# A change to a kernel

A Trainium2 kernel in raw Bass. Each change is traced through the code before it is run; then its result is given, and at the end why.

## The inputs

From the reference program:

~~~python
kernel_name = 'mk_lm_tower_d2_tok_ids256_r4_27cbf0'
~~~

The reference program's inputs, by name, type and shape:

~~~text
x: int32 [64, 256]
L0_tok_emb_2: float32 [125000, 64]
L0_tok_emb_3: float32 [125000, 64]
L0_tok_emb_4: float32 [125000, 64]
L0_attn_gamma: float32 [64]
L0_attn_beta: float32 [64]
L0_attn_Wq: float32 [64, 256]
L0_attn_Wk: float32 [64, 256]
L0_attn_Wv: float32 [64, 256]
L0_attn_Wg: float32 [64, 256]
L0_attn_bg: float32 [256]
L0_attn_Wo: float32 [256, 64]
L0_attn_bo: float32 [64]
L0_ffn_ln1_w: float32 [64]
L0_ffn_ln2_w: float32 [64]
L0_ffn_wq: float32 [64, 64]
L0_ffn_wk: float32 [32, 64]
L0_ffn_wv: float32 [32, 64]
L0_ffn_wo: float32 [64, 64]
L0_ffn_router_w: float32 [8, 64]
L0_ffn_w1: float32 [8, 170, 64]
L0_ffn_w2: float32 [8, 64, 170]
L0_ffn_w3: float32 [8, 170, 64]
L1_attn_W_in: float32 [64, 256]
L1_attn_conv_k: float32 [4, 128]
L1_attn_conv_b: float32 [128]
L1_attn_W_x: float32 [128, 144]
L1_attn_W_dt: float32 [16, 128]
L1_attn_b_dt: float32 [128]
L1_attn_A_log: float32 [128, 64]
L1_attn_D_param: float32 [128]
L1_attn_W_out: float32 [128, 64]
L1_ffn_Wr: float32 [64, 64]
L1_ffn_br: float32 [64]
L1_ffn_W1: float32 [64, 64, 128]
L1_ffn_b1: float32 [64, 128]
L1_ffn_W2: float32 [64, 128, 64]
L1_ffn_b2: float32 [64, 64]
~~~

## The kernel

This version passes the check below. Parts that the changes do not touch are left out, as marked.

~~~python
import math
from contextlib import ExitStack
import concourse.bass as bass
from concourse import mybir
F32 = mybir.dt.float32
BF16 = mybir.dt.bfloat16
I32 = mybir.dt.int32
U32 = mybir.dt.uint32
ALU = mybir.AluOpType
ACT = mybir.ActivationFunctionType
AX_X = mybir.AxisListType.X
P = 128
SEQ, LEN, D = 64, 256, 64
TILES = SEQ * LEN // P
VOCAB, PRIME = 125000, 31
LN_EPS, RMS_EPS = 1e-5, 1e-6
class Kit:
# ... lines 18 to 23 left out
    def sb(self, ctx, name, shape, dt=F32):
        return ctx.enter_context(self.nc.sbuf_tensor(name, shape, dt))
    def ps(self, ctx, name, shape, dt=F32):
        return ctx.enter_context(self.nc.psum_tensor(name, shape, dt))
# ... lines 28 to 31 left out
    def block(self, ctx, last=False):
# ... lines 33 to 39 left out
            def _(sp):
                for handle in done[0::5]:
                    sp.sem_clear(handle)
            @block.gpsimd
            def _(pool):
                for handle in done[1::5]:
                    pool.sem_clear(handle)
            @block.scalar
            def _(act):
                for handle in done[2::5]:
                    act.sem_clear(handle)
            @block.vector
            def _(dve):
                for handle in done[3::5]:
                    dve.sem_clear(handle)
            @block.tensor
            def _(pe):
                for handle in done[4::5]:
                    pe.sem_clear(handle)
    def hold(self, eng, sem, value):
        eng.wait_ge(sem, value)
        eng.sem_inc(self.held, 1)
def bcast(ap, n):
    return ap.unsqueeze(2).to_broadcast([ap.shape[0], ap.shape[1], n])
def embed_and_logits(nc, kit, a, H, YT, LOGITS):
    G = 8
    STEPS = TILES // G
    with ExitStack() as c:
        sb = lambda n, s, d=F32: kit.sb(c, n, s, d)
# ... lines 69 to 74 left out
        rows = sb("rows", [P, 3, TILES], U32)
# ... lines 76 to 83 left out
        ident = sb("ident1", [P, P])
# ... lines 85 to 92 left out
        tok_in, w_in, rows_ready, cleared = sem("tok_in"), sem("w_in"), sem("rows_ready"), sem("cleared")
# ... lines 94 to 97 left out
        block = kit.block(c)
        @block.sync
        def _(sp):
            sp.wait_ge(zero_ready, 1)
            sp.dma_start(tok_i[0:64, 4:260], a["x"]).then_inc(tok_in, 16)
            sp.dma_start(tok_i[64:128, 3:259], a["x"]).then_inc(tok_in, 16)
            sp.dma_start(ident[:], a["ident"]).then_inc(w_in, 16)
            sp.dma_start(wqk[:], a["attn_wqk"]).then_inc(w_in, 16)
            sp.dma_start(gb[:], a["attn_gb"]).then_inc(w_in, 16)
# ... lines 107 to 236 left out
def row_softmax(nc, kit, a, LOGITS, MIX):
    scale = 1.0 / (32 ** 0.5) / (LEN ** 0.5)
    with ExitStack() as c:
        sb = lambda n, s, d=F32: kit.sb(c, n, s, d)
        sem = lambda n: kit.sem(c, n)
        ident = sb("ident2", [P, P])
# ... lines 243 to 246 left out
        w_in, lmax, expd, twice_ready, t_done = sem("w_in2"), sem("lmax"), sem("expd"), sem("twice_ready"), sem("t_done2")
        block = kit.block(c)
        @block.sync
        def _(sp):
            sp.dma_start(ident[:], a["ident"]).then_inc(w_in, 16)
# ... lines 252 to 270 left out
        def _(act):
            act.wait_ge(lmax, 1)
            act.activation(prob[:], prob[:], ACT.Exp, scale=scale).then_inc(expd, 1)
        @block.tensor
        def _(pe):
            pe.wait_ge(w_in, 16)
            pe.wait_ge(twice_ready, 1)
            for p in range(4):
                tr = pe.transpose(ps_t[:, p, :], twice[:, p, :, :].rearrange("p k s -> p (k s)"), ident[:])
            tr.then_inc(t_done, 1)
def row_attention_out(nc, kit, a, H, YT, MIX, h1):
    N = TILES // 2
    with ExitStack() as c:
        sb = lambda n, s, d=F32: kit.sb(c, n, s, d)
        sem = lambda n: kit.sem(c, n)
        ident = sb("ident3", [P, P])
# ... lines 287 to 300 left out
        w_in, yt_ready, vg_done, v_out, gz_out, sig = (sem(n) for n in ("w_in3", "yt_ready3", "vg_done", "v_out", "gz_out", "sig"))
        o_done, og_out, t_done, ogt_out, h_done, h_out, stored = (sem(n) for n in ("o_done", "og_out", "t_done3", "ogt_out", "h_done", "h_out", "stored3"))
        block = kit.block(c)
        @block.sync
        def _(sp):
            for dst, src in ((ident[:], a["ident"]), (wvg[:], a["attn_wvg"]), (wo[:], a["attn_wo"]),
                             (bg[:], a["attn_bg"].to_broadcast([P, 256])), (bo[:], a["attn_bo"].to_broadcast([P, D]))):
                sp.dma_start(dst, src).then_inc(w_in, 16)
            with sp.Fori(0, N // 2) as i:
                kit.hold(sp, h_out, i * 2 + 2)
                for l2 in range(2):
                    sp.dma_start(h1.rearrange("s (lp l2) d -> l2 s lp d", l2=2)[l2][:, bass.ds(i * 4, 4), :],
                                 H[64 * l2:64 * l2 + 64, bass.ds(i * 4, 4), :]).then_inc(stored, 16)
            sp.wait_ge(stored, 16 * N)
        @block.gpsimd
        def _(pool):
            with pool.Fori(0, N // 2) as i:
                for b in range(2):
                    kit.hold(pool, vg_done, i * 2 + b + 1)
                    pool.tensor_copy(yt[:, b, :], YT[:, bass.ds(i * 2 + b, 1), :].rearrange("p a t -> p (a t)")).then_inc(yt_ready, 1)
        @block.scalar
        def _(act):
# ... lines 323 to 328 left out
            def turned(i, b):
                kit.hold(act, t_done, i * 2 + b + 1)
                act.activation(ogt[:, b].rearrange("p l k t -> p (l k t)"), ps_t[:].rearrange("p l k t -> p (l k t)"), ACT.Copy).then_inc(ogt_out, 1)
# ... lines 332 to 345 left out
        def _(dve):
# ... lines 347 to 351 left out
            def gated(i, b):
# ... lines 353 to 373 left out
        def _(pe):
# ... lines 375 to 394 left out
            def out_rows(i, b):
                kit.hold(pe, ogt_out, i * 2 + b + 1)
                for l in range(2):
                    for k in range(2):
                        mm = pe.matmul(ps_h[:, 2 * b + l, :], ogt[:, b, l, k, :], wo[:, k, :], start=(k == 0), stop=(k == 1))
                mm.then_inc(h_done, 1)
# ... lines 401 to 430 left out
def causal_attention(nc, kit, a, h1, H, X2):
    with ExitStack() as c:
        sb = lambda n, s, d=F32: kit.sb(c, n, s, d)
        sem = lambda n: kit.sem(c, n)
        ident = sb("ident4", [P, P])
        identb = sb("identb4", [P, P], BF16)
# ... lines 437 to 471 left out
        block = kit.block(c)
# ... lines 473 to 482 left out
        def _(sp):
            for dst, src in ((ident[:], a["ident"]), (maskf[:], a["causal"]), (wqkv[:], a["ffn_wqkv"]), (wo[:], a["ffn_wo"]),
                             (ln1[:], a["ffn_ln1"]), (rope[:], a["rope"])):
                sp.dma_start(dst, src).then_inc(s["w_in"], 16)
            with sp.Fori(0, SEQ) as n:
                kit.hold(sp, s["rows_in"], n * 16 + 16)
                sp.dma_start(H[:, bass.ds(n * 2, 2), :], h1.rearrange("s (two p) d -> p (s two) d", p=P)[:, bass.ds(n * 2, 2), :]).then_inc(s["rows_in"], 16)
            sp.wait_ge(s["rows_in"], 16 * SEQ + 16)
# ... lines 491 to 504 left out
        def _(dve):
# ... lines 506 to 511 left out
            dve.sem_inc(s["exps"], 1)
# ... lines 513 to 518 left out
            def step(b, par, tail=True, middle=True, head=True):
# ... lines 520 to 526 left out
                if head:
# ... lines 528 to 530 left out
                    dve.tensor_scalar(var[:, 1], st[:, 2], (1 + RMS_EPS) / D, RMS_EPS * LN_EPS, ALU.mult, ALU.add).then_inc(s["var_ready"], 1)
# ... lines 532 to 554 left out
        def _(act):
            act.wait_ge(s["w_in"], 96)
            act.wait_ge(s["zeroed"], 1)
            def step(b, par, tail=True, middle=True, head=True):
                n = b + 2
                if tail:
                    kit.hold(act, s["t_done"], b * 3 + 1)
                    act.activation(ET[:, 0], ps_t[:, 0], ACT.Copy).then_inc(s["t_outa"], 1)
                if middle:
                    kit.hold(act, s["v_done"], b + 2)
                    act.activation(v[:, 1 - par].rearrange("p t (h w) -> p t h w", h=4)[:, :, :, 0:16],
                                   ps_a[:, 0:2 * D].rearrange("p (t h c) -> p t h c", t=2, h=4), ACT.Copy).then_inc(s["v_out"], 1)
                if tail:
                    kit.hold(act, s["rwt_done"], b + 1)
                    act.activation(rwt[:], ps_b[0:64, LEN:2 * LEN], ACT.Copy).then_inc(s["rwt_out"], 1)
                if head:
                    kit.hold(act, s["ht_done"], n + 1)
                    act.activation(ht[:], ps_a[0:64, 0:LEN], ACT.Copy, scale=ln1[:]).then_inc(s["ht_out"], 1)
                if tail:
                    kit.hold(act, s["t_done"], b * 3 + 3)
                    act.activation(ET[:, 2], ps_t[:, 0], ACT.Copy).then_inc(s["t_outa"], 1)
                if middle:
# ... lines 577 to 583 left out
                    e.then_inc(s["exps"], 1)
            steps(act, step)
        @block.tensor
        def _(pe):
            pe.wait_ge(s["w_in"], 96)
            pe.wait_ge(s["mask_ready"], 1)
            skip = dict(skip_group_check=True)
# ... lines 591 to 614 left out
            def step(b, par, tail=True, middle=True, head=True):
# ... lines 616 to 641 left out
                if tail:
# ... lines 643 to 646 left out
                    for t, g, keys in ((0, 0, 0), (1, 1, 0), (1, 2, 1)):
                        for h in range(4):
                            mm = pe.matmul(ps_b[0:64, P * t:P * t + P], v[:, par, keys, 64 * h:64 * h + 64], ET[:, g, h, :],
                                           start=(g < 2 and h == 0), stop=(g != 1 and h == 3), **skip)
                    mm.then_inc(s["y_done"], 1)
                if head:
                    kit.hold(pe, s["q_out"], n + 1)
                    project(1)
                if tail:
                    kit.hold(pe, s["yt_out"], b + 1)
                    for t in range(2):
                        mm = pe.matmul(ps_b[:, 384 + 64 * t:448 + 64 * t], yt[:, P * t:P * t + P], wo[:], start=True, stop=True)
                    mm.then_inc(s["o_done"], 1)
            steps(pe, step)
def dense_experts(nc, kit, a, H, X2):
# ... lines 662 to 678 stand in the diff
        spreadf = sb("spreadf", [24, ROWS])
        spread = sb("spread", [24, ROWS], BF16)
        iota = sb("iota5", [P, T, NE])
        iotai = sb("iotai5", [P, T, NE], I32)
        sq = sb("sq5", [P, T, D])
# ... lines 684 to 731 stand in the diff
                x = X2[:, bass.ds(n * T, T), :]
                pool.tensor_tensor(sq[:], x, x, ALU.mult).then_inc(s["sq_ready"], 1)
            def addends(i):
# ... lines 735 to 921 stand in the diff
                for t in range(T):
                    mm = pe.transpose(ps_r[:, P * t:P * t + P], fl[:, t].rearrange("p k d -> p (k d)"), ident[:])
                mm.then_inc(s["flt_done"], 1)
# ... lines 925 to 986 stand in the diff
    PIECES = SC // 2
    TC = SC * LEN // P
    W = 2 * LEN
    CW = SC * LEN
    NS, DI, RANK = 64, 128, 16
    GROUP = 4
    with ExitStack() as c:
        sb = lambda n, s, d=F32: kit.sb(c, n, s, d)
        sem = lambda n: kit.sem(c, n)
        ident = sb("ident6", [P, P])
        w_in = sb("w_in6w", [D, 2 * DI])
        w_x = sb("w_x6", [DI, RANK + 2 * NS])
        w_dt = sb("w_dt6", [RANK, DI])
# ... lines 1000 to 1002 left out
        before = sb("before6", [NS, NS])
# ... lines 1004 to 1021 left out
        S = sb("S6", [DI, SC, LEN])
# ... lines 1023 to 1043 left out
        ps_x = [kit.ps(c, f"ps_x6{b}", [P, W]) for b in range(2)]
        ps_i = [kit.ps(c, f"ps_i6{b}", [P, W]) for b in range(2)]
        ps_g = kit.ps(c, "ps_g6", [P, W])
# ... lines 1047 to 1053 left out
        block = kit.block(c)
# ... lines 1055 to 1059 left out
        def _(sp):
            for dst, src in ((ident[:], a["ident"]), (w_in[:], a["mb_win"]), (w_x[:], a["mb_wx"]), (w_dt[:], a["mb_wdt"]),
                             (w_out[:], a["mb_wout"]), (chan[:], a["mb_chan"]), (A[:], a["mb_alog"]), (before[:], a["before"])):
                sp.dma_start(dst, src).then_inc(s["w_in"], 16)
            with sp.Fori(0, CHUNKS) as ch:
# ... lines 1065 to 1071 left out
                with sp.Fori(0, NS // GROUP ** 2) as far:
                    with sp.If(far * GROUP ** 2 < count):
                        with sp.Fori(0, GROUP) as mid:
                            with sp.If((far * GROUP + mid) * GROUP < count):
                                with sp.Fori(0, GROUP) as near:
                                    k = (far * GROUP + mid) * GROUP + near
                                    with sp.If(k < count):
                                        state = sp.value_load(todo_i[0:1, bass.ds(k, 1)], min_val=0, max_val=NS - 1)
                                        for j, dst, name in ((0, Bb, "b"), (1, Cb, "c")):
                                            kit.hold(sp, s[name + "_free"], done + k + 1)
                                            row = bc_dram[j, bass.ds(state, 1), bass.ds(ch * CW, CW)]
                                            sp.dma_start(flat(dst[:]), row.to_broadcast([DI, CW])).then_inc(s[name + "_in"], 16)
        @block.gpsimd
        def _(pool):
# ... lines 1086 to 1089 left out
            def roots(ch):
                kit.hold(pool, s["var_ready"], ch + 1)
                pool.tensor_tensor(rs[:], var[:], half[:], ALU.pow).then_inc(s["rs_ready"], 1)
# ... lines 1093 to 1109 left out
        def _(act):
# ... lines 1111 to 1113 left out
            with act.Fori(0, CHUNKS) as ch:
                def count(p):
                    return ch * PIECES + p + 1
                def two(p):
# ... lines 1118 to 1183 left out
        def _(dve):
# ... lines 1185 to 1205 left out
                dve.tensor_scalar(var[:], st[:, 2], 1.0 / D, LN_EPS, ALU.mult, ALU.add).then_inc(s["var_ready"], 1)
# ... lines 1207 to 1209 left out
            with dve.Fori(0, CHUNKS) as ch:
                for p in range(PIECES):
                    two = slice(2 * p, 2 * p + 2)
# ... lines 1213 to 1285 left out
                for p in range(PIECES):
                    two = slice(2 * p, 2 * p + 2)
                    dve.tensor_tensor(yg[:, two], Y[:, two], Gt[:, two], ALU.mult).then_inc(s["yg_ready"], 1)
                for g in range(2):
                    kit.hold(dve, s["o_done"], ch * 2 + g + 1)
                    rows = H[:, bass.ds(ch * TC + g * (TC // 2), TC // 2), :]
# ... lines 1292 to 1358 left out
    NE, HID = 64, 128
# ... lines 1360 to 1369 left out
def route_and_scatter(nc, kit, a, H, GATE, SLOT, OWNER, xs, SLOTS):
    NE, T = 64, 8
    STEPS = TILES // T
    G = 8
    Z = 2048
    with ExitStack() as c:
        sb = lambda n, s, d=F32: kit.sb(c, n, s, d)
        sem = lambda n: kit.sem(c, n)
        X = sb("X9", [P, TILES, D])
        ident = sb("ident9", [P, P])
        wr = sb("wr9", [D + 1, NE])
# ... lines 1381 to 1399 left out
        lg = sb("lg9", [P, 2, T, NE])
        top = sb("top9", [P, T, 8])
        topi = sb("topi9", [P, T, 8], U32)
        hot = sb("hot9", [P, 2, T, NE])
        both = sb("both9", [P, T, NE], BF16)
# ... lines 1405 to 1421 left out
        rows = sb("rows9", [P, 2, G, D])
        slot_now = sb("slot_now9", [P, 2, 2, G], U32)
        ps_x = kit.ps(c, "ps_x9", [P, T * P])
        ps_l = kit.ps(c, "ps_l9", [P, 512])
        ps_r = kit.ps(c, "ps_r9", [P, 512])
# ... lines 1427 to 1432 left out
        block = kit.block(c)
        @block.sync
        def _(sp):
            for dst, src in ((ident[:], a["ident"]), (wr[:], a["moe1_wr"]), (prior_f[:], a["prior"])):
                sp.dma_start(dst, src).then_inc(s["w_in"], 16)
            sp.wait_ge(s["ready"], 1)
            per = P * Z // D
            for j in range(SLOTS * P // per):
                sp.dma_start(xs[j * per:(j + 1) * per, :].rearrange("(p r) d -> p (r d)", p=P), zero[:]).then_inc(s["cleared"], 16)
# ... lines 1442 to 1473 left out
        def _(act):
            act.wait_ge(s["ready"], 1)
            def step(n, b):
                kit.hold(act, s["xt_done"], n + 1)
                for half_ in range(2):
                    cols = slice(half_ * (T * P // 2), (half_ + 1) * (T * P // 2))
# ... lines 1480 to 1508 left out
                dve.tensor_scalar(var[:], st[:, 2], 1.0 / D, LN_EPS, ALU.mult, ALU.add).then_inc(s["var_ready"], 1)
# ... lines 1510 to 1595 left out
        def _(pe):
            pe.wait_ge(s["w_in"], 48)
            pe.wait_ge(s["ready"], 2)
            skip = dict(skip_group_check=True)
# ... lines 1600 to 1610 left out
            def ranks(n, later=True):
# ... lines 1612 to 1615 left out
                for t in range(T):
                    src, to = (seen_b[:], T) if t == 0 else (both[:, t - 1], T - t)
# ... lines 1618 to 1635 left out
def run_experts(nc, kit, a, OWNER, xs, ys, SLOTS):
    NE, HID, T, BUF = 64, 128, 4, 4
    GROUPS = SLOTS // T
    with ExitStack() as c:
        sb = lambda n, s, d=F32: kit.sb(c, n, s, d)
        sem = lambda n: kit.sem(c, n)
        ident = sb("ident10", [P, P])
# ... lines 1643 to 1648 left out
        ps_x = kit.ps(c, "ps_x10", [P, 2, T * P])
# ... lines 1650 to 1655 left out
        block = kit.block(c)
# ... lines 1657 to 1669 left out
        def _(act):
            def rows(g, b):
                kit.hold(act, s["t_done"], g + BUF + 1)
                act.activation(xt[0:D, b], ps_x[0:D, b, :], ACT.Copy).then_inc(s["xt_out"], 1)
            def hidden(g, b):
                kit.hold(act, s["h_done"], g + 1)
                act.activation(h[:, b], ps_h[:, b], ACT.Relu).then_inc(s["h_out"], 1)
# ... lines 1677 to 1699 left out
        def _(dve):
# ... lines 1701 to 1707 left out
            def out_rows(g, b):
                kit.hold(dve, s["y_done"], g + BUF + 1)
                dve.tensor_copy(y[:, b], ps_y[:, b, 0:T * D].rearrange("p (t d) -> p t d", t=T)).then_inc(s["y_out"], 1)
# ... lines 1711 to 1717 left out
        def _(pe):
            pe.wait_ge(s["w_in"], 16)
            pe.wait_ge(s["ready"], 1)
            skip = dict(skip_group_check=True)
# ... lines 1722 to 1726 left out
            def hidden(g, use, b):
                kit.hold(pe, s["xt_out"], g + 1)
                kit.hold(pe, s["w_got"][b], use * (16 * T) + 16 * T)
                for t in range(T):
                    mm = pe.matmul(ps_h[:, b % 2, P * t:P * t + P], w[0:D + 1, b, t, 0:HID], xt[:, b % 2, P * t:P * t + P], start=True, stop=True)
                mm.then_inc(s["h_done"], 1)
            def down(g, b):
                kit.hold(pe, s["h_out"], g + 1)
                kit.hold(pe, s["y_out"], g + 1)
                pe.matmul(ps_y[:, b % 2, 0:T * D].rearrange("p (t d) -> p t d", t=T), bias[:], w[:, b, :, 0:D], start=True, stop=False, **skip)
                for t in range(T):
                    mm = pe.matmul(ps_y[:, b % 2, D * t:D * t + D], h[:, b % 2, P * t:P * t + P], w[:, b, t, HID:HID + D], start=False, stop=True, **skip)
                mm.then_inc(s["y_done"], 1)
# ... lines 1740 to 1756 left out
def combine(nc, kit, H, GATE, SLOT, ys, out):
    T = 8
    STEPS = TILES // T
    with ExitStack() as c:
        sb = lambda n, s, d=F32: kit.sb(c, n, s, d)
# ... lines 1762 to 1764 left out
        acc = sb("acc11", [P, 2, 2, T, D])
        picked = kit.indirect["fetched"]
        free, ready = sem("free11"), sem("ready11")
        stored = [sem("stored11_0"), sem("stored11_1")]
        block = kit.block(c, last=True)
        @block.gpsimd
        def _(pool):
            with pool.Fori(0, STEPS // 2) as i:
                for b in range(2):
                    kit.hold(pool, free, i * 2 + b + 1)
                    pool.tensor_copy(now[:, b], SLOT[:, :, bass.ds((i * 2 + b) * T, T)])
                    pool.drain()
                    for t in range(T):
                        for j in range(2):
                            pool.indirect_dma_start(got[:, b, j, t, :], None, ys,
                                                    bass.IndirectOffsetOnAxis(ap=now[:, b, j, t:t + 1], axis=0)).then_inc(picked[b], 16)
        @block.vector
        def _(dve):
            dve.sem_inc(free, 2)
            dve.sem_inc(stored[0], 16)
            dve.sem_inc(stored[1], 16)
            with dve.Fori(0, STEPS // 2) as i:
                for b in range(2):
# ... lines 1788 to 1792 left out
                    dve.tensor_tensor(acc[:, b, 1], got[:, b, 1], bcast(GATE[:, 1, here], D), ALU.mult).then_inc(free, 1)
# ... lines 1794 to 1796 left out
                    dve.tensor_tensor(acc[:, b, 0], acc[:, b, 0], H[:, here, :], ALU.add).then_inc(ready, 1)
        @block.sync
        def _(sp):
            o = out.rearrange("s (two p) d -> p (s two) d", p=P)
            with sp.Fori(0, STEPS // 2) as i:
                for b in range(2):
                    n = i * 2 + b
                    kit.hold(sp, ready, n + 1)
                    sp.dma_start(o[:, bass.ds(n * T, T), :], acc[:, b, 0]).then_inc(stored[b], 16)
            for b in range(2):
                sp.wait_ge(stored[b], 16 * (STEPS // 2 + 1))
def build(nc, a, out):
    h1 = nc.dram_tensor("h1", (SEQ, LEN, D), F32).ap()
    with ExitStack() as top:
        kit = Kit(nc, top)
        with ExitStack() as c:
            H = kit.sb(c, "H_rows", [P, TILES, D])
# ... lines 1814 to 1819 left out
        H = kit.sb(top, "H", [P, TILES, D])
# ... lines 1821 to 1827 left out
def kernel(**inputs):
# ... lines 1829 to 1833 left out
    feed = {"x": w["x"], "emb2": w["L0_tok_emb_2"], "emb3": w["L0_tok_emb_3"], "emb4": w["L0_tok_emb_4"],
# ... lines 1835 to 1841 left out
    feed["attn_gb"] = np.tile(np.stack([w["L0_attn_gamma"], w["L0_attn_beta"]], 1), (2, 1))
# ... lines 1843 to 1849 left out
    def heads(wt, kv):
        o = np.zeros((2, 64, 4, 32), f32)
        for h in range(4):
            rows = wt[(h // 2 if kv else h) * 16:][:16]
            o[0, :, h, :16] = rows.T
            o[1, :, h, :8], o[1, :, h, 8:16] = rows[8:].T, rows[:8].T
        return o.reshape(2, 64, 128)
    wq, wk = heads(w["L0_ffn_wq"], False), heads(w["L0_ffn_wk"], True)
    wv = np.repeat(w["L0_ffn_wv"].reshape(2, 16, 64), 2, axis=0).reshape(64, 64).T
    feed["ffn_wqkv"] = np.concatenate([wq[0], wq[1], wk[0], wk[1], wv], 1)
    feed["ffn_wo"] = w["L0_ffn_wo"].T
    feed["ffn_ln1"] = w["L0_ffn_ln1_w"].reshape(64, 1)
    feed["ffn_ln2"] = np.tile(w["L0_ffn_ln2_w"].reshape(64, 1), (2, 1))
    freq = 1.0 / 10000.0 ** (np.arange(0, 16, 2, dtype=f32) / 16)
    ang = np.outer(np.arange(256, dtype=f32), freq).astype(f32)
    rope = np.zeros((4, 32, 2, 256), f32)
    rope[:, :8, 0] = rope[:, 8:16, 0] = np.cos(ang).T
# ... lines 1867 to 1874 stand in the diff
    feed["moe0_wr"] = w["L0_ffn_router_w"].T
    feed["moe0_spread"] = np.tile(np.repeat(np.eye(8, dtype=f32), 170, axis=1), (3, 1))
    feed["mb_win"], feed["mb_wx"] = w["L1_attn_W_in"], w["L1_attn_W_x"]
    feed["mb_wdt"], feed["mb_wout"] = w["L1_attn_W_dt"], w["L1_attn_W_out"]
    feed["mb_chan"] = np.concatenate([w["L1_attn_conv_k"].T, np.stack([w["L1_attn_conv_b"], w["L1_attn_b_dt"], w["L1_attn_D_param"]], 1)], 1)
    feed["mb_alog"] = w["L1_attn_A_log"]
    feed["before"] = np.triu(np.ones((64, 64), f32), 1)
    feed["moe1_wr"] = np.concatenate([w["L1_ffn_Wr"], w["L1_ffn_br"][None]], 0)
    moe1 = np.zeros((64, 128, 192), f32)
    moe1[:, :64, :128], moe1[:, 64, :128] = w["L1_ffn_W1"], w["L1_ffn_b1"]
    moe1[:, 65, :64], moe1[:, :, 128:] = w["L1_ffn_b2"], w["L1_ffn_W2"]
    feed["moe1_w"] = moe1
    feed["prior"] = np.triu(np.ones((128, 128), f32), 1)
    nc = _bacc.Bacc("TRN2", target_bir_lowering=False, num_devices=1)
# ... lines 1889 to 1897 left out
~~~

## The check

Each version is built for the chip and then run in the instruction-level simulator with its race detector on. The run must end, and the outputs must be finite and agree with the reference within bounds. A version can fail by a data race, a semaphore race, a deadlock, NaN or inf, wrong values, a read of memory that it has not written, or a refusal by the build. The simulator fills memory that was never written with NaN and refuses most reads of bytes that still belong to an earlier tile.

## Change 1, to the kernel above

~~~diff
--- before.py
+++ after.py
@@ -662,17 +662,19 @@
     NE, HID = 8, 170
     ROWS = NE * HID
     CH = -(-ROWS // P)
+    LAST = CH - 1
+    PAIRS = LAST // 2
     T = 4
     BLOCKS = TILES // T
     W = T * P
+    SL = 4
     size = [min(P, ROWS - P * j) for j in range(CH)]
     with ExitStack() as c:
         sb = lambda n, s, d=F32: kit.sb(c, n, s, d)
         sem = lambda n: kit.sem(c, n)
         ident = sb("ident5", [P, P])
-        identb = sb("identb5", [P, P], BF16)
-        wide_w = sb("wide_w5", [P, ROWS])
-        w_split = sb("w_split5", [P, 2, 3, ROWS], BF16)
+        fold = sb("fold5", [P, D])
+        w13 = sb("w13_5", [P, ROWS])
         w2 = sb("w2_5", [P, CH, D])
         wr = sb("wr_5", [64, NE])
         ln2 = sb("ln2", [P, 1])
@@ -684,48 +686,52 @@
         st = sb("st5", [P, T])
         var = sb("var5", [P, T])
         half = sb("half5", [P, T])
-        euler = sb("euler5", [P, T, NE])
         rs = sb("rs5", [P, T])
         fl = sb("fl5", [P, T, 2, D])
-        flt = sb("flt", [P, W])
-        xa = sb("xa5", [P, 2, W], BF16)
-        xb = sb("xb5", [P, 2, W], BF16)
+        flt = sb("flt", [P, 2, W])
         lg = sb("lg5", [P, T, NE])
-        pr = sb("pr5", [P, T, NE])
+        top = sb("top5", [P, T, 8])
+        gap = sb("gap5", [P, T, 8])
+        th = sb("th5", [P, T, 8])
+        es = sb("es5", [P, 3, T, 8])
+        topi = sb("topi5", [P, T, 8], U32)
+        topf = sb("topf5", [P, T, 2])
         m = sb("m5", [P, 4, T])
-        top = sb("top5", [P, T, 8])
-        topi = sb("topi5", [P, T, 8], U32)
-        topf = sb("topf5", [P, T, 8])
+        tp = sb("tp5", [P, T, 2])
+        gt = sb("gt5", [P, T, 2])
         hot = sb("hot5", [P, 2, T, NE])
         wt = sb("wt5", [P, T, NE])
-        rest = sb("rest5", [P, 2, T, NE])
-        w3b = sb("w3b", [P, T, 3, NE], BF16)
+        rest = sb("rest5", [P, T, NE])
+        wb = sb("wb5", [P, 2, T, NE], BF16)
+        w3 = sb("w3_5", [P, T, 3, NE])
         wtt = sb("wtt", [24, 2, W], BF16)
-        gate = sb("gate5", [P, 2, W])
-        up = sb("up5", [P, 2, W])
-        hid = sb("hid5", [P, 2, W])
+        gate = sb("gate5", [P, SL, W])
+        up = sb("up5", [P, SL, W])
+        wide_s = sb("wide5", [P, SL, W])
+        hid = sb("hid5", [P, SL, W])
+        od = sb("od5", [P, W])
         acc = sb("acc5", [P, T, D])
-        ps_u = kit.ps(c, "ps_u", [P, 2, 2, W])
-        ps_w = kit.ps(c, "ps_w", [P, W])
-        ps_d = kit.ps(c, "ps_d", [P, 512])
-        ps_r = kit.ps(c, "ps_r", [P, W])
-        ps_x = kit.ps(c, "ps_x", [P, 1024], BF16)
-        names = ("w_in ready sq_ready var_ready fl_ready flt_done flt_out router lg_ready exp_done w_ready wtt_done wtt_out "
-                 "ups split acc_ready x0_out half_ready wide gated hidden down out").split()
+        ps_g = kit.ps(c, "ps_g5", [P, 2, W])
+        ps_u = kit.ps(c, "ps_u5", [P, 3, W])
+        ps_w = kit.ps(c, "ps_w5", [P, W])
+        ps_d = kit.ps(c, "ps_d5", [P, W])
+        ps_r = kit.ps(c, "ps_r5", [P, W])
+        names = ("w_in ready sq_ready var_ready fl_ready flt_done flt_out router lg_out gap_ready th_ready w_ready wtt_done wtt_out "
+                 "ups gated upped wide wide_free wide_out hid_p hid_d down od_out o_done acc_ready out").split()
         s = {n: sem(n + "_5") for n in names}
         block = kit.block(c)
         @block.sync
         def _(sp):
-            for dst, src in ((ident[:], a["ident"]), (w2[:], a["moe0_w2"]), (wr[:], a["moe0_wr"]), (ln2[:], a["ffn_ln2"]), (spreadf[:], a["moe0_spread"])):
+            for dst, src in ((ident[:], a["ident"]), (w2[:], a["moe0_w2"]), (wr[:], a["moe0_wr"]), (ln2[:], a["ffn_ln2"]),
+                             (spreadf[:], a["moe0_spread"]), (w13[:], a["moe0_w13"])):
                 sp.dma_start(dst, src).then_inc(s["w_in"], 16)
-            for j, name in enumerate(("moe0_w1", "moe0_w3")):
-                if j:
-                    sp.wait_ge(s["half_ready"], 1)
-                sp.dma_start(wide_w[:], a[name]).then_inc(s["w_in"], 16)
+        def taken(j, i):
+            return i * LAST + (LAST + j - SL + 1 if j >= SL else {0: 9, 1: 10, 2: 7, 3: 8}[j])
+        def spent(j, i):
+            return i * (PAIRS + 1) + (PAIRS + 1 + (j - SL) // 2 + 1 if j >= SL else {0: 5, 1: 5, 2: 6, 3: 4}[j])
         @block.gpsimd
         def _(pool):
             pool.memset(half[:], -0.5)
-            pool.memset(euler[:], math.e)
             pool.iota(iotai[:], pattern=[[0, T], [1, NE]], base=0, channel_multiplier=0).then_inc(s["ready"], 1)
             pool.drain()
             def squares(n):
@@ -735,187 +741,195 @@
                 kit.hold(pool, s["out"], i + 1)
                 rows = bass.ds(i * T, T)
                 pool.tensor_tensor(acc[:], X2[:, rows, :], H[:, rows, :], ALU.add).then_inc(s["acc_ready"], 1)
-            def split(n, b):
-                kit.hold(pool, s["x0_out"], n + 1)
-                pool.drain()
-                pool.tensor_tensor(flt[64:P], flt[64:P], xa[64:P, b], ALU.subtract)
-                pool.drain()
-                pool.tensor_copy(xa[64:P, b], flt[64:P])
-                pool.drain()
-                pool.tensor_tensor(xb[64:P, b], flt[64:P], xa[64:P, b], ALU.subtract).then_inc(s["split"], 1)
-                pool.drain()
-            def flat_rows(n):
+            def flat_rows(n, later=True):
                 kit.hold(pool, s["var_ready"], n + 1)
                 pool.tensor_tensor(rs[:], var[:], half[:], ALU.pow)
                 pool.drain()
+                if later:
+                    kit.hold(pool, s["flt_done"], n)
                 x = X2[:, bass.ds(n * T, T), :]
                 pool.tensor_tensor(fl[:, :, 0], x, bcast(rs[:], D), ALU.mult)
                 pool.tensor_tensor(fl[:, :, 1], x, bcast(rs[:], D), ALU.mult).then_inc(s["fl_ready"], 1)
-            def exps(n):
-                kit.hold(pool, s["lg_ready"], n + 1)
-                pool.tensor_tensor(pr[:], euler[:], lg[:], ALU.pow).then_inc(s["exp_done"], 1)
-            def block_of(i, b):
-                flat_rows(i + 1)
-                exps(i + 1)
-                split(i + 1, 1 - b)
-                addends(i)
+            def hidden(i, j):
+                r, k = slice(0, size[j]), j % SL
+                kit.hold(pool, s["upped"], i * CH + j + 3)
+                kit.hold(pool, s["wide_out"], i * LAST + j + 1)
+                kit.hold(pool, s["down"], spent(j, i))
+                pool.tensor_tensor(hid[r, k], up[r, k], wide_s[r, k], ALU.mult).then_inc(s["hid_p"], 1)
+            def block_of(i, two=True, three=True):
+                for j in range(LAST):
+                    hidden(i, j)
+                    if j == 2 and two:
+                        flat_rows(i + 2)
+                    if j == 7:
+                        addends(i)
+                    if j == 8 and three:
+                        squares(i + 3)
             squares(0)
-            flat_rows(0)
-            exps(0)
-            split(0, 0)
+            flat_rows(0, later=False)
             squares(1)
-            with pool.Fori(0, BLOCKS // 2 - 1) as i:
-                for b in range(2):
-                    block_of(i * 2 + b, b)
-                    squares(i * 2 + b + 2)
-            block_of(BLOCKS - 2, 0)
-            addends(BLOCKS - 1)
+            flat_rows(1)
+            squares(2)
+            with pool.Fori(0, BLOCKS - 3) as i:
+                block_of(i)
+            block_of(BLOCKS - 3, three=False)
+            block_of(BLOCKS - 2, two=False, three=False)
+            block_of(BLOCKS - 1, two=False, three=False)
         @block.vector
         def _(dve):
             dve.wait_ge(s["w_in"], 96)
             dve.wait_ge(s["ready"], 1)
             dve.sem_inc(s["out"], 1)
-            dve.tensor_copy(identb[:], ident[:])
+            dve.sem_inc(s["gated"], 2)
+            dve.sem_inc(s["upped"], 2)
+            dve.sem_inc(s["hid_p"], LAST)
+            dve.sem_inc(s["down"], PAIRS + 1)
+            dve.sem_inc(s["wide_free"], 1)
+            dve.sem_inc(s["od_out"], 1)
+            dve.tensor_tensor(fold[:], ident[:, 0:D], ident[:, D:P], ALU.add)
             dve.tensor_copy(spread[:], spreadf[:])
             dve.tensor_copy(iota[:], iotai[:]).then_inc(s["ready"], 1)
             dve.drain()
-            for j in range(2):
-                if j:
-                    dve.wait_ge(s["w_in"], 112)
-                w0, w1, w2_ = w_split[:, j, 0], w_split[:, j, 1], w_split[:, j, 2]
-                dve.tensor_copy(w0, wide_w[:])
-                dve.drain()
-                dve.tensor_tensor(wide_w[:], wide_w[:], w0, ALU.subtract)
-                dve.drain()
-                dve.tensor_copy(w1, wide_w[:])
-                dve.drain()
-                dve.tensor_tensor(w2_[0:64], wide_w[0:64], w1[0:64], ALU.subtract)
-                dve.tensor_copy(w2_[64:P], w0[64:P])
-                dve.drain()
-                dve.sem_inc(s["half_ready"], 1)
             def variance(n):
                 kit.hold(dve, s["sq_ready"], n + 1)
                 dve.tensor_reduce(st[:], sq[:], AX_X, ALU.add)
                 dve.drain()
                 dve.tensor_scalar(var[:], st[:], 1.0 / D, RMS_EPS, ALU.mult, ALU.add).then_inc(s["var_ready"], 1)
-            def shifted(n):
+            def ranked(n):
                 kit.hold(dve, s["router"], n + 1)
-                dve.tensor_copy(lg[:], ps_r[:, 0:T * NE].rearrange("p (t e) -> p t e", e=NE))
-                dve.drain()
-                dve.tensor_reduce(m[:, 0], lg[:], AX_X, ALU.max)
-                dve.drain()
-                dve.tensor_tensor(lg[:], lg[:], bcast(m[:, 0], NE), ALU.subtract).then_inc(s["lg_ready"], 1)
-            def shares(n):
-                kit.hold(dve, s["exp_done"], n + 1)
-                dve.tensor_reduce(m[:, 1], pr[:], AX_X, ALU.add)
-                dve.drain()
-                dve.reciprocal(m[:, 2], m[:, 1])
-                dve.drain()
-                dve.tensor_tensor(pr[:], pr[:], bcast(m[:, 2], NE), ALU.mult)
-                dve.drain()
-            def best(n):
+                dve.tensor_copy(lg[:], ps_r[:, 0:T * NE].rearrange("p (t e) -> p t e", e=NE)).then_inc(s["lg_out"], 1)
+                dve.drain()
                 for t in range(T):
-                    dve.max(top[:, t], pr[:, t])
-                dve.drain()
+                    dve.max(top[:, t], lg[:, t])
+                dve.drain()
+                dve.tensor_tensor(gap[:], top[:], bcast(top[:, :, 0], 8), ALU.subtract).then_inc(s["gap_ready"], 1)
                 for t in range(T):
-                    dve.max_index(topi[:, t], top[:, t], pr[:, t])
-                dve.tensor_tensor(m[:, 1], top[:, :, 0], top[:, :, 1], ALU.add)
-                dve.drain()
-            def chosen(n):
-                dve.tensor_scalar(m[:, 2], m[:, 1], 1e-9, None, ALU.add)
-                dve.tensor_copy(topf[:], topi[:])
-                dve.drain()
-                dve.reciprocal(m[:, 3], m[:, 2])
+                    dve.max_index(topi[:, t], top[:, t], lg[:, t])
+            def powers(n):
+                kit.hold(dve, s["th_ready"], n + 1)
+                dve.tensor_scalar(es[:, 0], th[:], -1.0, 1.0, ALU.mult, ALU.add)
+                dve.tensor_scalar(es[:, 1], th[:], 1.0, None, ALU.add)
+                dve.drain()
+                dve.reciprocal(es[:, 2], es[:, 0])
+                dve.tensor_copy(topf[:], topi[:, :, 0:2])
+                dve.drain()
+                dve.tensor_tensor(es[:, 0], es[:, 1], es[:, 2], ALU.mult)
                 for j in range(2):
                     dve.tensor_tensor(hot[:, j], iota[:], topf[:, :, j:j + 1].to_broadcast([P, T, NE]), ALU.is_equal)
                 dve.drain()
+            def shares(n):
+                dve.tensor_reduce(m[:, 0], es[:, 0], AX_X, ALU.add)
+                dve.drain()
+                dve.reciprocal(m[:, 1], m[:, 0])
+                dve.drain()
+                dve.tensor_tensor(tp[:], es[:, 0, :, 0:2], bcast(m[:, 1], 2), ALU.mult)
+                dve.drain()
+                dve.scalar_tensor_tensor(m[:, 2], tp[:, :, 0], 1e-9, tp[:, :, 1], ALU.add, ALU.add)
+                dve.drain()
+                dve.reciprocal(m[:, 3], m[:, 2])
+                dve.drain()
+                dve.tensor_tensor(gt[:], tp[:], bcast(m[:, 3], 2), ALU.mult)
+                dve.drain()
             def weights(n):
-                dve.tensor_tensor(hot[:, 0], hot[:, 0], hot[:, 1], ALU.add)
-                dve.tensor_tensor(wt[:], pr[:], bcast(m[:, 3], NE), ALU.mult)
-                dve.drain()
-                dve.tensor_tensor(wt[:], wt[:], hot[:, 0], ALU.mult)
+                for j in range(2):
+                    dve.tensor_tensor(hot[:, j], hot[:, j], gt[:, :, j:j + 1].to_broadcast([P, T, NE]), ALU.mult)
+                dve.drain()
+                dve.tensor_tensor(wt[:], hot[:, 0], hot[:, 1], ALU.add)
+                dve.drain()
+                dve.tensor_copy(wb[:, 0], wt[:])
                 dve.drain()
             def parts(n):
-                dve.tensor_copy(w3b[:, :, 0], wt[:])
-                dve.drain()
-                dve.tensor_tensor(rest[:, 0], wt[:], w3b[:, :, 0], ALU.subtract)
-                dve.drain()
-                dve.tensor_copy(w3b[:, :, 1], rest[:, 0])
-                dve.drain()
-                dve.tensor_tensor(rest[:, 1], rest[:, 0], w3b[:, :, 1], ALU.subtract)
-                dve.drain()
-                dve.tensor_copy(w3b[:, :, 2], rest[:, 1]).then_inc(s["w_ready"], 1)
-            def hidden(n, j, b):
-                r, buf = slice(0, size[j]), (j + b) % 2
-                kit.hold(dve, s["gated"], n * CH + j + 1)
-                dve.tensor_tensor(up[r, buf], ps_u[r, buf, 1], gate[r, buf], ALU.mult)
-                dve.drain()
-                kit.hold(dve, s["wide"], n * CH + j + 1)
-                dve.tensor_tensor(hid[r, buf], ps_w[r], up[r, buf], ALU.mult).then_inc(s["hidden"], 1)
+                dve.tensor_copy(w3[:, :, 0], wb[:, 0])
+                dve.tensor_tensor(rest[:], wt[:], wb[:, 0], ALU.subtract)
+                dve.drain()
+                dve.tensor_copy(wb[:, 1], rest[:])
+                dve.drain()
+                dve.tensor_copy(w3[:, :, 1], wb[:, 1])
+                dve.tensor_tensor(w3[:, :, 2], rest[:], wb[:, 1], ALU.subtract).then_inc(s["w_ready"], 1)
+            def hidden(i, j, b):
+                r, k = slice(0, size[j]), j % SL
+                kit.hold(dve, s["gated"], i * CH + j + 3)
+                kit.hold(dve, s["hid_p"], taken(j, i))
+                dve.tensor_tensor(up[r, k], ps_u[r, j % 3], gate[r, k], ALU.mult).then_inc(s["upped"], 1)
+                if j == LAST:
+                    dve.drain()
+                    kit.hold(dve, s["wide"], i * CH + j + 1)
+                    kit.hold(dve, s["down"], spent(j, i))
+                    dve.tensor_tensor(hid[r, k], ps_w[r], up[r, k], ALU.mult).then_inc(s["hid_d"], 1)
+                    dve.sem_inc(s["wide_free"], 1)
+            def gathered(i):
+                kit.hold(dve, s["down"], (i + 2) * (PAIRS + 1))
+                dve.tensor_copy(od[:], ps_d[:]).then_inc(s["od_out"], 1)
             def output(i):
                 rows = H[:, bass.ds(i * T, T), :]
                 kit.hold(dve, s["acc_ready"], i + 1)
-                kit.hold(dve, s["down"], i + 1)
-                dve.tensor_tensor(rows, acc[:], ps_d[:, 0:T * D].rearrange("p (t d) -> p t d", t=T), ALU.add).then_inc(s["out"], 1)
-            def block_of(i, b, before=True, after=True):
+                kit.hold(dve, s["o_done"], i + 1)
+                dve.tensor_tensor(rows, acc[:], ps_r[:, 0:T * D].rearrange("p (t d) -> p t d", t=T), ALU.add).then_inc(s["out"], 1)
+            def block_of(i, b, before=True, after=True, two=True):
                 for j in range(CH):
                     hidden(i, j, b)
-                    if j == 0 and before:
+                    if before and j == 2:
+                        gathered(i - 1)
+                    if before and j == 6:
                         output(i - 1)
+                    if two and j == 1:
+                        variance(i + 2)
                     if after:
-                        {0: variance, 3: shifted, 4: shares, 5: best, 6: chosen, 7: weights, 8: parts}.get(j, lambda n: None)(i + 1)
+                        {3: ranked, 5: powers, 7: shares, 8: weights, 9: parts}.get(j, lambda n: None)(i + 1)
             variance(0)
-            shifted(0)
-            for piece in (shares, best, chosen, weights, parts):
+            variance(1)
+            for piece in (ranked, powers, shares, weights, parts):
                 piece(0)
             block_of(0, 0, before=False)
-            with dve.Fori(0, BLOCKS // 2 - 1) as i:
+            with dve.Fori(0, BLOCKS // 2 - 2) as i:
+                block_of(i * 2 + 1, 1)
+                block_of(i * 2 + 2, 0)
+            block_of(BLOCKS - 3, 1)
+            block_of(BLOCKS - 2, 0, two=False)
+            block_of(BLOCKS - 1, 1, after=False, two=False)
+            gathered(BLOCKS - 1)
+            output(BLOCKS - 1)
+        @block.scalar
+        def _(act):
+            act.wait_ge(s["w_in"], 96)
+            def flat_at(n, b):
+                kit.hold(act, s["flt_done"], n + 1)
+                act.activation(flt[:, b], ps_r[:], ACT.Copy, scale=ln2[:]).then_inc(s["flt_out"], 1)
+            def curve(n):
+                kit.hold(act, s["gap_ready"], n + 1)
+                act.activation(th[:], gap[:], ACT.Tanh, scale=0.5).then_inc(s["th_ready"], 1)
+            def turned(n, b):
+                kit.hold(act, s["wtt_done"], n + 1)
+                act.activation(wtt[:, b], ps_r[0:24, :], ACT.Copy).then_inc(s["wtt_out"], 1)
+            def block_of(i, b, after=True):
+                for j in range(CH):
+                    r, k = slice(0, size[j]), j % SL
+                    kit.hold(act, s["ups"], i * CH + j + 1)
+                    act.activation(gate[r, k], ps_g[r, (j + b) % 2], ACT.Silu).then_inc(s["gated"], 1)
+                    if j != LAST:
+                        kit.hold(act, s["wide"], i * CH + j + 1)
+                        kit.hold(act, s["hid_p"], taken(j, i))
+                        act.activation(wide_s[r, k], ps_w[r], ACT.Copy).then_inc(s["wide_out"], 1)
+                        act.sem_inc(s["wide_free"], 1)
+                    if after:
+                        if j == 1:
+                            flat_at(i + 1, 1 - b)
+                        if j == 4:
+                            curve(i + 1)
+                        if j == LAST:
+                            turned(i + 1, 1 - b)
+            flat_at(0, 0)
+            curve(0)
+            turned(0, 0)
+            block_of(0, 0)
+            with act.Fori(0, BLOCKS // 2 - 1) as i:
                 block_of(i * 2 + 1, 1)
                 block_of(i * 2 + 2, 0)
             block_of(BLOCKS - 1, 1, after=False)
-            output(BLOCKS - 1)
-        @block.scalar
-        def _(act):
-            act.wait_ge(s["w_in"], 112)
-            def flat_at(n):
-                kit.hold(act, s["flt_done"], n + 1)
-                act.activation(flt[:], ps_r[:], ACT.Copy, scale=ln2[:]).then_inc(s["flt_out"], 1)
-                act.drain()
-            def whole(b):
-                act.activation(xa[:, b], flt[:], ACT.Copy)
-            def lower(b):
-                act.activation(xb[0:64, b], flt[0:64], ACT.Copy).then_inc(s["x0_out"], 1)
-            def turned(n, b):
-                kit.hold(act, s["wtt_done"], n + 1)
-                act.activation(wtt[:, b], ps_x[0:24, 0:W], ACT.Copy).then_inc(s["wtt_out"], 1)
-            def block_of(i, n, b):
-                for j in range(CH):
-                    r, buf = slice(0, size[j]), (j + b) % 2
-                    kit.hold(act, s["ups"], i * CH + j + 1)
-                    act.activation(gate[r, buf], ps_u[r, buf, 0], ACT.Silu).then_inc(s["gated"], 1)
-                    if n is not None:
-                        if j == 2:
-                            flat_at(n)
-                        if j == 3:
-                            whole(1 - b)
-                        if j == 4:
-                            lower(1 - b)
-                        if j == 10:
-                            turned(n, 1 - b)
-            flat_at(0)
-            whole(0)
-            lower(0)
-            turned(0, 0)
-            with act.Fori(0, BLOCKS // 2 - 1) as i:
-                block_of(i * 2, i * 2 + 1, 0)
-                block_of(i * 2 + 1, i * 2 + 2, 1)
-            block_of(BLOCKS - 2, BLOCKS - 1, 0)
-            block_of(BLOCKS - 1, None, 1)
         @block.tensor
         def _(pe):
-            pe.wait_ge(s["w_in"], 112)
+            pe.wait_ge(s["w_in"], 96)
             pe.wait_ge(s["ready"], 2)
-            pe.wait_ge(s["half_ready"], 2)
             skip = dict(skip_group_check=True)
             def turn_rows(n):
                 kit.hold(pe, s["fl_ready"], n + 1)
@@ -925,62 +939,77 @@
             def router(n, b):
                 kit.hold(pe, s["flt_out"], n + 1)
                 for t in range(T):
-                    mm = pe.matmul(ps_r[:, NE * t:NE * t + NE], flt[0:64, P * t:P * t + P], wr[:], start=True, stop=True)
+                    mm = pe.matmul(ps_r[:, NE * t:NE * t + NE], flt[0:64, b, P * t:P * t + P], wr[:], start=True, stop=True)
                 mm.then_inc(s["router"], 1)
             def turn_weights(n):
                 kit.hold(pe, s["w_ready"], n + 1)
                 for t in range(T):
-                    mm = pe.transpose(ps_x[0:24, P * t:P * t + P], w3b[:, t].rearrange("p k e -> p (k e)"), identb[:])
+                    mm = pe.transpose(ps_r[0:24, P * t:P * t + P], w3[:, t].rearrange("p k e -> p (k e)"), ident[:])
                 mm.then_inc(s["wtt_done"], 1)
             def ups(i, j, b):
                 r = slice(0, size[j])
                 cols = slice(P * j, P * j + size[j])
-                for which in range(2):
-                    for part, x in ((0, xa), (1, xa), (2, xb)):
-                        mm = pe.matmul(ps_u[r, (j + b) % 2, which], w_split[:, which, part, cols], x[:, b], start=(part == 0), stop=(part == 2))
-                mm.then_inc(s["ups"], 1)
+                kit.hold(pe, s["gated"], i * CH + j + 1)
+                kit.hold(pe, s["upped"], i * CH + j + (1 if j < 2 else 0))
+                pe.matmul(ps_g[r, (j + b) % 2], w13[0:64, cols], flt[0:64, b], start=True, stop=True)
+                pe.matmul(ps_u[r, j % 3], w13[64:P, cols], flt[64:P, b], start=True, stop=True).then_inc(s["ups"], 1)
             def wide(i, j, b):
                 r = slice(0, size[j])
+                kit.hold(pe, s["wide_free"], i * CH + j + 1)
                 pe.matmul(ps_w[r], spread[:, P * j:P * j + size[j]], wtt[:, b], start=True, stop=True).then_inc(s["wide"], 1)
-            def block_of(i, n, b):
+            def down(i, k):
+                if k == 0:
+                    kit.hold(pe, s["od_out"], i + 1)
+                if k == PAIRS:
+                    kit.hold(pe, s["hid_d"], i + 1)
+                else:
+                    kit.hold(pe, s["hid_p"], i * LAST + LAST + 2 * k + 2)
+                for j in range(2 * k, min(2 * k + 2, CH)):
+                    q = slice(64 * (j % 2), 64 * (j % 2) + 64)
+                    r = slice(0, size[j])
+                    mm = pe.matmul(ps_d[q], w2[r, j, :], hid[r, j % SL], start=(k == 0), stop=(j >= LAST - 1), **skip)
+                mm.then_inc(s["down"], 1)
+            def out_rows(i):
+                kit.hold(pe, s["od_out"], i + 2)
+                for t in range(T):
+                    mm = pe.matmul(ps_r[:, D * t:D * t + D], od[:, P * t:P * t + P], fold[:], start=True, stop=True)
+                mm.then_inc(s["o_done"], 1)
+            def block_of(i, b, before=True, after=True):
                 for j in range(CH):
-                    if j + 1 < CH:
-                        ups(i, j + 1, b)
-                    elif n is not None:
-                        kit.hold(pe, s["split"], n + 1)
-                        ups(n, 0, 1 - b)
-                    kit.hold(pe, s["hidden"], i * CH + j + 1)
-                    if j + 1 < CH:
-                        wide(i, j + 1, b)
-                    elif n is not None:
-                        kit.hold(pe, s["wtt_out"], n + 1)
-                        wide(n, 0, 1 - b)
                     if j == 0:
-                        kit.hold(pe, s["out"], i + 1)
-                    r = slice(0, size[j])
-                    for t in range(T):
-                        mm = pe.matmul(ps_d[:, D * t:D * t + D], hid[r, (j + b) % 2, P * t:P * t + P], w2[r, j, :],
-                                       start=(j == 0 and t == 0), stop=(j == CH - 1 and t == T - 1), **skip)
-                    if n is not None:
-                        if j == 1:
-                            turn_rows(n)
+                        kit.hold(pe, s["flt_out"], i + 1)
+                    ups(i, j, b)
+                    if j == 0:
+                        kit.hold(pe, s["wtt_out"], i + 1)
+                    wide(i, j, b)
+                    if before and j == 1:
+                        down(i - 1, PAIRS - 1)
+                    if before and j == 2:
+                        down(i - 1, PAIRS)
+                    if j >= SL and j % 2 == 0:
+                        down(i, (j - SL) // 2)
+                    if after:
+                        if j == 0:
+                            turn_rows(i + 1)
                         if j == 2:
-                            router(n, 1 - b)
-                        if j == 9:
-                            turn_weights(n)
-                mm.then_inc(s["down"], 1)
+                            router(i + 1, 1 - b)
+                        if j == LAST:
+                            turn_weights(i + 1)
+                    if before and j == 5:
+                        if after:
+                            kit.hold(pe, s["lg_out"], i + 2)
+                        out_rows(i - 1)
             turn_rows(0)
             router(0, 0)
             turn_weights(0)
-            pe.wait_ge(s["split"], 1)
-            ups(0, 0, 0)
-            pe.wait_ge(s["wtt_out"], 1)
-            wide(0, 0, 0)
+            block_of(0, 0, before=False)
             with pe.Fori(0, BLOCKS // 2 - 1) as i:
-                block_of(i * 2, i * 2 + 1, 0)
-                block_of(i * 2 + 1, i * 2 + 2, 1)
-            block_of(BLOCKS - 2, BLOCKS - 1, 0)
-            block_of(BLOCKS - 1, None, 1)
+                block_of(i * 2 + 1, 1)
+                block_of(i * 2 + 2, 0)
+            block_of(BLOCKS - 1, 1, after=False)
+            down(BLOCKS - 1, PAIRS - 1)
+            down(BLOCKS - 1, PAIRS)
+            out_rows(BLOCKS - 1)
 UNDERFLOW = -104.0
 def mamba(nc, kit, a, H, bc_dram):
     CHUNKS, SC = 8, 8
@@ -1867,8 +1896,7 @@
     rope[:, :8, 1], rope[:, 8:16, 1] = -np.sin(ang).T, np.sin(ang).T
     feed["rope"] = rope.reshape(128, 2, 256)
     feed["causal"] = np.where(np.tril(np.ones((128, 128), bool)), 0.0, NEG).astype(f32)
-    feed["moe0_w1"] = np.tile(w["L0_ffn_w1"].reshape(1360, 64).T, (2, 1))
-    feed["moe0_w3"] = np.tile(w["L0_ffn_w3"].reshape(1360, 64).T, (2, 1))
+    feed["moe0_w13"] = np.concatenate([w["L0_ffn_w1"].reshape(1360, 64).T, w["L0_ffn_w3"].reshape(1360, 64).T], 0)
     w2 = np.zeros((11 * 128, 64), f32)
     w2[:1360] = w["L0_ffn_w2"].transpose(0, 2, 1).reshape(1360, 64)
     feed["moe0_w2"] = w2.reshape(11, 128, 64).transpose(1, 0, 2)
~~~

### Trace

1. Hunks in order.
   - Constants: `LAST`=10, `PAIRS`=5, `SL`=4. CH=11, size[10]=80, BLOCKS=32, W=512.
   - Tiles: bf16 splits go. `fold`, `w13`, `wide_s`, `od`, `w3` and the softmax tiles arrive. `gate/up/hid` get 4 slots and `flt` gets 2. PSUM becomes ps_g (2), ps_u (3), ps_w, ps_d, ps_r.
   - sync: six DMAs on w_in. `taken` and `spent` are added.
   - gpsimd: does `hidden` for chunks 0..9, `flat_rows(i+2)` and `squares(i+3)`.
   - vector: initial credits, tanh-based shares, `up`, chunk 10, `gathered`, `output`.
   - scalar: Silu, copy of ps_w to wide_s, Tanh, and a separate `wide_free` increment.
   - tensor: fp32 ups, transposed down into ps_d, `out_rows` through fold.
   - feed: w1 and w3 stacked into one [128,1360] array.

2. Space. PSUM holds 2+3+1+1+1 = 8 banks, which is exact. SBUF loses about 16 KiB of splits and 4 KiB of xa/xb, and gains 12 KiB (gate/up/hid), 8 (wide_s), 2 (flt) and 2 (od). Growth is near 4 KiB and the tiles are far below 208 KiB even with H and X2 at 32 KiB each.

3. Start-up. w_in reaches 96 and all waits ask 96. `ready` reaches 2 through the iota copy, which DVE issues after its credits, so PE starts after the credits. `spread` is first read in `wide(0,..)`, behind `wtt_out`, itself behind `w_ready` and several DVE drains. `fold` is read later still.

4. Does ps_g get overwritten early? Global chunk G=11i+j, bank parity (i+j)%2. The wait `gated >= G+1` with credit 2 means G-1 chunks done, so chunk G-2 has been read. Closed.

5. ps_u, bank j%3. For j>=2 the wait `upped >= G`, credit 2, means chunk G-3 is read. At j=0 bank 0 was last used by chunk 9; the wait 11i+1 means 11i-1 done, chunk 9 included. At j=1 bank 1 was chunk 10; the wait 11i+2 means all 11i done. The same waits free gate slots, including slot 2 (chunk 10) before j=2.

6. `taken` for up and wide_s. j=4: 10i+11, chunk 0 done. j=10: 10i+17, chunk 6 done. j=0: 10i+9, previous chunk 8. j=1: +10, chunk 9. j=2: +7, chunk 6; chunk 10 used up[2] on DVE itself and was never put in wide_s. j=3: +8, chunk 7. All match credit 10.

7. `spent` for hid, credit 6, six groups a block. j=4: 6i+7, group 0. j=10: 6i+10, group 3, chunks 6 and 7. j=0,1: 6i+5, group 4. j=2: 6i+6, group 5 (chunk 10). j=3: 6i+4, group 3. Matching.

8. Is there a cycle? At j=4 PE waits `hid_p` 10i+12, pool chunks 0 and 1. Those need up 0,1, wide_s 0,1 and previous group 4, which PE issues at j=1. Chunk 10 on DVE needs group 3, issued by PE right after wide(10). `turn_weights(i+1)` needs parts at DVE j=9. Pool's addends at j=7 need `output(i-1)` at DVE j=6, which needs out_rows at PE j=5, which needs gathered at j=2 and ranked at j=3. No cycle appears.

9. ps_r. turn_rows(i+1) follows `wtt_out`; router follows `flt_out`; out_rows follows `lg_out` i+2; turn_weights follows w_ready, issued after output(i-1) and drains. The tail's `out_rows(31)` follows od_out, after output(30). Ordered.

10. ps_d and od. Even chunks write partitions 0..63, odd ones 64..127, each started at k=0 in its own quadrants. stop falls on chunks 9 and 10. down(i,0) waits od_out i+1, that is gathered(i-1). fold adds both halves, so the values match the old sum. ps_g and ps_u are separate banks for row tiles 0 and 64.

11. Pool and variance. Block 0 calls variance(2), with squares(2) in the prelude; last trips give variance(31) from block 29 and squares(31) from block 28. `flt_done >= n` guards fl. squares(n) comes after the previous var_ready wait and after rs has read var. Good.

12. Shares: (1+tanh(g/2))/(1-tanh(g/2)) = exp(g), g<=0, denominator in [1,2]. top holds all eight experts, so the sum is the full softmax. Drains separate each dependent DVE pair. The bf16 parts wb0, wb1 and the remainder rebuild the weight.

13. ps_w has one bank, so does each reader finish before the next write? PE waits `kit.hold(pe, s["wide_free"], i * CH + j + 1)`. Trip 0: credit 1 meets 1. Trip 1 needs 2, supplied by ACT:
   `act.activation(wide_s[r, k], ps_w[r], ACT.Copy).then_inc(s["wide_out"], 1)` then `act.sem_inc(s["wide_free"], 1)`.
   The counts are right, with 10 from ACT and 1 from DVE a block. But the increment is not attached to the activation and no drain stands between. By the Trainium skill's PSUM page, a semaphore increment on a trailing sequencer instruction waits only for dispatch, so with no drain or covering wait between it is no completion signal; it can ride on the producing instruction or on a drain.

14. Does another wait cover that? ups(1) waits gated 2, met by the credit alone. In a middle trip ups(G+1) waits gated G+2, meaning chunks through G-1; ACT's copy of G comes after Silu G. down at j=4 waits for pool chunks 0 and 1 only, after wide(4) is issued. `wide_out` is awaited by pool, and PE meets it through much older hid_p values. Nothing orders matmul wide(G+1) after the ACT read of wide(G).

15. The chunk 10 site is alike: `tensor_tensor(hid[r, k], ps_w[r], ...).then_inc(s["hid_d"], 1)` then `dve.sem_inc(s["wide_free"], 1)`. PE's wide(i+1,0) is issued before it waits hid_d at down(i,5) in j=2. The removed code put a `dve.drain()` before `dve.sem_inc(s["half_ready"], 1)`; here there is none.

16. Weighing. Slot counts and arithmetic hold. The gap found is ps_w: PE may write the bank that ACT (or DVE at chunk 10) is still reading, from block 0's wide(1) on. An unordered PSUM access should be reported before values matter. The remaining doubt is whether the simulator treats the standalone increment as ordered behind the previous engine instruction.

Verdict before the run: it fails with a data race (chance of passing: 30 in 100).

### Result

The version failed with a data race.

~~~text
PsumBankConflict: PSUM bank conflict (core 0): PE WRITE(ps_w5) and the earlier Activation READ(ps_w5) both use PSUM bank 5, partitions 0-31, and nothing orders them: the earlier instruction is Activation instruction #1142 and engine PE is only synchronized with Activation instructions through #1140.
Prior Instruction I-3433 : ACT Activation out=[dt.float32@wide5_set:[[2048, 128], [1, 512]]] in=[dt.float32@ps_w5_set:[[512, 128], [1, 512]], 0, 1, 0] func=ActivationFunctionType.Copy  update:S[wide_out_5]++1
Current Instruction I-3983 :  PE Matmult out=[dt.float32@ps_w5_set:[[512, 128], [1, 512]]] in=[dt.bfloat16@wtt_set:[[1024, 24], [1, 512]], dt.bfloat16@spread_set+128:[[1360, 24], [1, 128]]] start_tensor_calc=True stop_tensor_calc=True tile_size=(32, 128) tile_position=(0, 0)  update:S[wide_5]++1
~~~

## Trying a fix

Step 13 found this fault, and step 15 its twin at chunk 10. The message's Activation #1142 is the `wide_s` copy reading `ps_w5`, bank 5; PE's `wide` matmul is ordered only through #1140. Each bare `wide_free` increment needs its read finished first; both sites need mending.

~~~diff
--- before.py
+++ after.py
@@ -857,4 +857,5 @@
                     kit.hold(dve, s["down"], spent(j, i))
                     dve.tensor_tensor(hid[r, k], ps_w[r], up[r, k], ALU.mult).then_inc(s["hid_d"], 1)
+                    dve.drain()
                     dve.sem_inc(s["wide_free"], 1)
             def gathered(i):
@@ -911,4 +912,5 @@
                         kit.hold(act, s["hid_p"], taken(j, i))
                         act.activation(wide_s[r, k], ps_w[r], ACT.Copy).then_inc(s["wide_out"], 1)
+                        act.drain()
                         act.sem_inc(s["wide_free"], 1)
                     if after:
~~~

Each drain makes the engine finish its read of `ps_w` before `wide_free` rises, so the next `wide` matmul follows that read. The passing kernel already ordered `half_ready` by a drain and a bare increment. Counts, holds and space stay as they were, and no wait is added across engines. What remains is a second fault hidden by this early stop, or values off from the tanh form or the single fp32 products; the recount shows neither. Chance of passing: 80 in 100.

The patched version passed the check.

The pass confirms that the drains order PE's refill behind the reads in the simulator; the patched version was not run on a chip. The patch cures the fault: `wide_free` keeps its counts and rises only once the copy or the product is finished. On ACT and DVE the next instruction now also waits for the drain. The message named the ACT read alone, so no run proves the chunk 10 drain by itself.

## Why change 1 failed

The Trainium skill's PSUM page decides the case: a standalone increment waits only until earlier instructions are dispatched, so a completion signal is an increment attached to the reader or put on a drain. The patch issues a separate increment behind a drain instead, the form that the passing kernel used for `half_ready` and that the simulator accepts.

Before the change, PE held `hidden` at `i * CH + j + 1` before `wide(i, j + 1, b)`, and that increment rode on the DVE product that read `ps_w`.

A chip is exposed too. PE could write the bank and quadrant that ACT is reading, and the same page gives `PSUM_COLLISION` and wrong read data.

The trace in hindsight. The trace's forecast of a data race was right. Steps 13 and 14 decided it, and both hold: the increment is loose, and no other wait covers the pair.

The failing run settles the doubt in step 16: the checker does not treat the loose increment as ordered behind the read. Step 15's second site, chunk 10 on DVE, is not in the message. It has the same form, and the patched version puts a drain there as well. The slot counts of steps 4 to 8 rest on lines that the patch keeps, and the patched version passed in the simulator.

To carry over. When a change frees a PSUM bank through a semaphore, check that the increment rides on the instruction that reads the bank or on a later compute instruction of the same engine, that a drain stands between read and increment, or that another wait orders the next write behind the read. A correct count on a separate `sem_inc` behind the read does not by itself order the next matmul.
